# A change to a kernel

A Trainium2 kernel in raw Bass. Each change is traced through the code before it is run; then its result is given, and at the end why.

## The inputs

The reference program's inputs, by name, type and shape:

~~~text
L0_attn_a_x: float32 [1, 1024, 256]
L0_attn_a_W_in: float32 [256, 1344]
L0_attn_a_b_in: float32 [1344]
L0_attn_a_conv_w: float32 [4, 1, 768]
L0_attn_a_conv_b: float32 [768]
L0_attn_a_A_log: float32 [64]
L0_attn_a_dt_bias: float32 [64]
L0_attn_a_D_param: float32 [64]
L0_attn_a_norm_w: float32 [512]
L0_attn_a_W_out: float32 [512, 256]
L0_attn_a_b_out: float32 [256]
L0_attn_b_Wq: float32 [2048, 256]
L0_attn_b_Wk: float32 [512, 256]
L0_attn_b_Wv: float32 [512, 256]
L0_attn_b_Wo: float32 [256, 2048]
L0_ffn_ln_w: float32 [256]
L0_ffn_ff_ln_w: float32 [256]
L0_ffn_wq: float32 [256, 2048]
L0_ffn_wk: float32 [256, 512]
L0_ffn_wv: float32 [256, 512]
L0_ffn_wo: float32 [2048, 256]
L0_ffn_wg: float32 [256, 16]
L0_ffn_w1: float32 [16, 256, 256]
L0_ffn_w3: float32 [16, 256, 256]
L0_ffn_w2: float32 [16, 256, 256]
~~~

## The kernel

This version passes the check below. Parts that the changes do not touch are left out, as marked.

~~~python
from contextlib import ExitStack
import numpy as np
import concourse.bass as bass
from concourse import mybir
F32 = mybir.dt.float32
F32R = mybir.dt.float32r
BF16 = mybir.dt.bfloat16
U32 = mybir.dt.uint32
ALU = mybir.AluOpType
ACT = mybir.ActivationFunctionType
AX = mybir.AxisListType
P = 128
L = 1024
D = 256
NT = L // P
DK = D // P
HQ, HKV, HD = 32, 8, 64
G = HQ // HKV
GW = (G + 2) * HD
STEPS = HKV * NT
BODY = 2 * NT
NE, TOPK, HH = 16, 4, 256
INNER, DST, NH, HP, TAPS = 512, 128, 64, 8, 4
CH = 64
CONVD = INNER + 2 * DST
NX = CONVD // P
NZ = INNER // P
NEG = -1.0e30
def ax(ap, n):
    return ap.unsqueeze(1).broadcast_to([ap.shape[0], n, ap.shape[1]])
def bx(ap, n):
    return ap.unsqueeze(len(ap.shape)).broadcast_to(list(ap.shape) + [n])
class Core:
    def __init__(self, nc, ctx, dram):
        self.nc, self.ctx, self.dram = nc, ctx, dram
        self.sems, self.before = {}, {}
        self.phase = 0
        sb = self.sb
        self.x = sb("x_res", [P, NT, D])
        self.u = sb("u_res", [P, NT, D])
# ... lines 41 to 47 stand in the diff
        return (ctx or self.ctx).enter_context(self.nc.sbuf_tensor(name, shape, dt))
    def sem(self, name):
        if name not in self.sems:
            self.sems[name] = self.ctx.enter_context(self.nc.semaphore(name))
            self.before[self.sems[name]] = 0
        return self.sems[name]
    def count(self, sem, n, loop=None):
        if loop is None:
            assert n >= 1
            return self.before[sem] + n
        return loop[0] * loop[1] + (self.before[sem] + n)
    def own(self, sem):
        self.before[sem] += 1
        return self.before[sem]
    def done(self, counts):
        for sem, n in counts.items():
            self.before[sem] += n
def normalise(c, src, layer, rms_eps, w_cols, hT, dst, splits=None, exact=True):
    nc, count, own = c.nc, c.count, c.own
    with ExitStack() as ctx:
# ... lines 68 to 74 left out
        centred, squared, vard, rstdd, t0d, r2d = (
            c.sem(x) for x in ("nrm_centred", "nrm_squared", "nrm_var", "nrm_rstd", "nrm_t0", "nrm_r2"))
        normed, turned, evac, evac32 = (c.sem(x) for x in ("nrm_out", "nrm_turned", "nrm_evac", "nrm_evac32"))
        dve, pool = c.sem("dve_own"), c.sem("pool_own")
        banks = c.psum
        fused = layer and rms_eps is not None
        last_r = r2d if fused else rstdd
        with nc.Block() as block:
            @block.vector
            def _(v):
                if layer:
                    v.tensor_reduce(mean, src[:, :, :], AX.X, ALU.add).then_inc(dve, 1)
                    v.wait_ge(dve, own(dve))
                    v.tensor_scalar(mean, mean, 1.0 / D, None, ALU.mult).then_inc(dve, 1)
                    v.wait_ge(dve, own(dve))
                    v.tensor_tensor(cen[:, :, :], src[:, :, :], bx(mean, D), ALU.subtract).then_inc(centred, 1)
                v.wait_ge(squared, count(squared, 1))
                v.tensor_reduce(ssq, sq[:, :, :], AX.X, ALU.add).then_inc(dve, 1)
                v.wait_ge(dve, own(dve))
# ... lines 94 to 107 left out
                for k in range(DK):
                    v.tensor_tensor(hn[:, :, k * P:(k + 1) * P], cen[:, :, k * P:(k + 1) * P],
                                    bx(r2 if fused else rstd, P), ALU.mult).then_inc(normed, 1)
                if fused:
                    v.tensor_tensor(dst[:, :, :], cen[:, :, :], bx(rstd, D), ALU.mult)
                if splits:
                    hi, lo = splits
                    for b in range(2 * DK):
                        k, half = b // 2, b % 2
                        cols = slice(half * 512, half * 512 + 512)
# ... lines 118 to 121 left out
            def _(g):
                g.memset(st[:, 7, :], -0.5).then_inc(pool, 1)
                g.wait_ge(pool, own(pool))
# ... lines 125 to 130 left out
            def _(a):
# ... lines 132 to 134 left out
                for b in range(2 * DK):
                    k, half = b // 2, b % 2
                    cols = slice(half * 512, half * 512 + 512)
# ... lines 138 to 148 left out
            def _(t):
                for b in range(2 * DK):
                    k, half = b // 2, b % 2
                    t.wait_ge(normed, count(normed, k + 1))
                    for j in range(4):
                        ins = t.transpose(banks[:, b, j * P:(j + 1) * P],
                                          hn[:, half * 4 + j, k * P:(k + 1) * P], c.ident[:, :])
# ... lines 156 to 179 stand in the diff
        sb = lambda name, shape, dt=F32: c.sb(f"{name}{ph}", shape, dt, ctx)
# ... lines 181 to 407 stand in the diff
    with ExitStack() as ctx:
        ph = c.phase
        c.phase += 1
        sb = lambda name, shape, dt=F32: c.sb(f"{name}{ph}", shape, dt, ctx)
# ... lines 412 to 419 left out
        logits_done, ready, exps = (c.sem(x) for x in ("rt_logits", "rt_shifted", "rt_exp"))
        dve = c.sem("dve_own")
        iota = c.consts[:, 0:NE]
        with nc.Block() as block:
# ... lines 424 to 431 left out
            def _(a):
                a.wait_ge(ready, count(ready, 1))
                a.activation(ex[:, :, :], ex[:, :, :], ACT.Exp).then_inc(exps, 1)
            @block.vector
            def _(v):
                v.wait_ge(logits_done, count(logits_done, 1))
                v.tensor_copy(logits[:, :, :].rearrange("p t e -> p (t e)"), c.psum[:, 0, 0:NT * NE]).then_inc(dve, 1)
                v.wait_ge(dve, own(dve))
# ... lines 440 to 442 left out
                v.wait_ge(dve, own(dve))
# ... lines 444 to 446 left out
                v.wait_ge(dve, own(dve))
                v.tensor_copy(idxf[:, :, :], idx[:, :, :])
                v.tensor_tensor(ex[:, :, :], top[:, :, 0:TOPK], bx(top[:, :, 0], TOPK), ALU.subtract).then_inc(ready, 1)
                v.wait_ge(exps, count(exps, 1))
                v.tensor_reduce(den[:, :], ex[:, :, :], AX.X, ALU.add).then_inc(dve, 1)
                v.wait_ge(dve, own(dve))
# ... lines 453 to 470 left out
def experts(c, h_hi, h_lo, gates, w_dram, acc):
    nc, count, own = c.nc, c.count, c.own
    banks = c.psum
    names = ["mx_load", "mx_whi", "mx_wlo", "mx_a", "mx_tanh", "mx_t1", "mx_s", "mx_hi", "mx_lo", "mx_y", "mx_acc"]
    names[0:1] = ["mx_load0", "mx_load1"]
    load0, load1, whi_done, wlo_done, a_done, tanh_done, t1_done, s_done, hi_done, lo_done, y_done, acc_done = (
        c.sem(x) for x in names)
    loaded = (load0, load1)
    with ExitStack() as ctx:
        ph = c.phase
        c.phase += 1
        sb = lambda name, shape, dt=F32: c.sb(f"{name}{ph}", shape, dt, ctx)
# ... lines 483 to 496 left out
        def spans(eng, program, first):
            turns = NE // 2 - 2
            for q in range(-1, first):
                program(q, None)
            with eng.Fori(0, turns, 1) as it:
                for q in range(first, first + 4):
                    program(q, it)
            for q in range(first + 4 * turns, NH2):
                program(q, None)
        PASSES = ((0, 0), (0, 1), (1, 0))
        with nc.Block() as block:
# ... lines 508 to 520 left out
            def _(pe):
                def program(q, it):
# ... lines 523 to 554 left out
            def _(a):
# ... lines 556 to 560 left out
                def program(q, it):
                    if q < 0:
                        return split(0, None)
                    for m in range(2):
                        unit = 2 * q + m
                        a.wait_ge(a_done, count(a_done, unit + 1, lp(it, 8)))
                        if it is not None or unit >= 2:
                            a.wait_ge(t1_done, count(t1_done, unit - 1, lp(it, 8)))
                        a.activation(th[m][:, :], banks[:, 2 * m, :], ACT.Tanh, scale=0.5).then_inc(tanh_done, 1)
                        a.wait_ge(s_done, count(s_done, unit + 1, lp(it, 8)))
                        if it is not None or q >= 2:
                            a.wait_ge(y_done, count(y_done, 2 * (q - 1), lp(it, 8)))
                        a.activation(ahi[q % 2][:, m, :], s2[m][:, :], ACT.Copy).then_inc(hi_done, 1)
                    if q % 2 == 0 and (it is not None or q // 2 + 1 < NE):
                        split(q // 2 + 1, it)
                spans(a, program, 3)
            @block.vector
            def _(v):
                def program(q, it):
# ... lines 580 to 601 left out
                def add(p, it):
# ... lines 603 to 635 left out
        sb = lambda name, shape, dt=F32: c.sb("mb_" + name, shape, dt, ctx)
        self.hT = sb("hT", [P, DK, L])
        self.w_in = sb("w_in", [P, DK, 2 * INNER + 2 * DST + NH])
        self.w_out = sb("w_out", [P, NZ, D])
        self.cols = sb("cols", [P, 48])
# ... lines 641 to 660 left out
def mamba_front(c, m):
    nc, count, own = c.nc, c.count, c.own
    banks = c.psum
    with ExitStack() as ctx:
        sb = lambda name, shape, dt=F32: c.sb("mf_" + name, shape, dt, ctx)
# ... lines 666 to 829 left out
def mamba_scan(c, m):
    nc, count, own = c.nc, c.count, c.own
    banks = c.psum
    diag = banks[0:CH, 2:4, :].rearrange("p b n -> p (b n)")
    shared = banks[:, 7, :]
# ... lines 835 to 840 left out
    per = {s: 1 for s in (stage_done, xdb_done, xdr_done, g_done, gm_done, y1_done, y_done, t_done, yt_done, gz_done,
                          sq_done, out_done, var_done, pow_done, x_done)}
# ... lines 843 to 845 left out
    with ExitStack() as ctx:
        sb = lambda name, shape, dt=F32: c.sb("ms_" + name, shape, dt, ctx)
# ... lines 848 to 865 left out
        def real(n, it):
            return it is not None or 0 <= n < NT
        def at(sem, n, j=1, it=None):
            k = per[sem]
            return count(sem, k * n + j, None if it is None else (it, 2 * k))
        def tile(n, width, it):
            return slice(n * width, (n + 1) * width) if it is None else bass.ds(it * (2 * width) + n * width, width)
        def spans(eng, program):
            for n in (-1, 0, 1):
                program(n, None)
            with eng.Fori(0, NT // 2 - 2, 1) as it:
                for n in (2, 3):
                    program(n, it)
            for n in range(NT - 2, NT + 1):
                program(n, None)
        def back(n, g, k):
            return (n, g - k) if g >= k else (n - 1, g - k + NG)
        with nc.Block() as block:
            @block.tensor
            def _(pe):
                def step(n, it):
                    for g in range(NG):
# ... lines 888 to 940 left out
                        n2, g2 = back(n, g, 2)
# ... lines 942 to 955 left out
            def _(a):
                def step(n, it):
                    for g in range(NG):
# ... lines 959 to 975 left out
                        if real(n, it):
                            a.wait_ge(seg_done, at(seg_done, n, g + 1, it))
                            n2, g2 = back(n, g, 2)
# ... lines 979 to 989 left out
            def _(q):
# ... lines 991 to 994 left out
                def step(n, it):
                    for g in range(NG):
                        k, gk = (n, g + 2) if g + 2 < NG else (n + 1, g + 2 - NG)
                        if real(k, it):
                            if real(n, it):
                                q.wait_ge(seg_done, at(seg_done, n, g + 1, it))
                            d = (m.dA[:, 8 * NG * k + 8 * gk:8 * NG * k + 8 * gk + 8] if it is None
                                 else m.dA[:, bass.ds(it * (2 * NH) + (NH * k + 8 * gk), 8)])
                            q.tensor_tensor(rbuf[gk % 2][:, :, :], bx(d, CH), ax(m.within, 8), ALU.mult).then_inc(rb_done, 1)
                        if g == 6 and real(n - 1, it):
                            q.wait_ge(var_done, at(var_done, n - 1, 1, it))
                            q.wait_ge(init_done, count(init_done, 1))
                            q.tensor_tensor(var[:, 1:2], var[:, 0:1], var[:, 3:4], ALU.pow).then_inc(pow_done, 1)
                spans(q, step)
            @block.vector
            def _(v):
                def step(n, it):
                    for g in range(NG):
                        n1, g1 = back(n, g, 1)
# ... lines 1014 to 1092 left out
        counts = {s: k * NT for s, k in per.items()}
        counts[init_done] = 1
        c.done(counts)
class AttentionWeights:
# ... lines 1097 to 1099 left out
        self.rope = c.sb(name + "_rope", [P, 2, NT, HD], F32, ctx)
        self.loaded = c.ctx.enter_context(c.nc.semaphore(name + "_loaded"))
        self.dram = [dram[name + "_wqkv"], dram[name + "_wo"], dram[name + "_rope"]]
    def load(self, eng):
        wqkv, wo, rope = self.dram
        eng.dma_start(self.wqkv[:, :, :], wqkv.rearrange("(k p) n -> p k n", p=P)).then_inc(self.loaded, 16)
        eng.dma_start(self.wo[:, :, :], wo.rearrange("(k p) n -> p k n", p=P)).then_inc(self.loaded, 16)
        eng.dma_start(self.rope[:, :, :, :], rope).then_inc(self.loaded, 16)
    def arrived(self, eng):
        eng.wait_ge(self.loaded, 48)
# ... lines 1110 to 1118 left out
def hybrid_program(nc, d, out):
    with ExitStack() as ctx:
# ... lines 1121 to 1126 left out
        with ExitStack() as mctx:
            m = MambaMemory(c, mctx)
            with nc.Block() as block:
                @block.sync
                def _(sp):
                    sp.dma_start(c.x[:, :, :], d["x"].rearrange("(t p) d -> p t d", p=P)).then_inc(loads, 16)
                    sp.dma_start(c.ident[:, :], d["ident"]).then_inc(loads, 16)
                    sp.dma_start(c.consts[:, :], d["consts"]).then_inc(loads, 16)
                    sp.dma_start(m.w_in[:, :, :], d["w_in"].rearrange("(k p) n -> p k n", p=P)).then_inc(loads, 16)
                    sp.dma_start(m.cols[:, :], d["cols"]).then_inc(loads, 16)
# ... lines 1137 to 1139 left out
                    sp.dma_start(wg[:, :, :], d["wg"].rearrange("(k p) n -> p k n", p=P)).then_inc(loads, 16)
                    sp.dma_start(c.ln_cols[:, :, :], d["ln_cols"]).then_inc(loads, 16)
                    ffn.load(sp)
                @block.vector
                def _(v):
# ... lines 1145 to 1150 stand in the diff
        attn = AttentionWeights(c, ctx, "attn", d)
        hT = c.sb("hT", [P, DK, L])
        h_hi = c.sb("h_hi", [P, DK, L], F32R)
        h_lo = c.sb("h_lo", [P, DK, L], F32R)
        def feed_forward():
            normalise(c, c.x, True, 1e-5, c.ln_cols[:, 0, :], hT, c.u)
            attention(c, hT, ffn.wqkv, ffn.wo, ffn.rope, c.u)
            normalise(c, c.u, False, 1e-5, c.ln_cols[:, 1, :], hT, None, (h_hi, h_lo))
# ... lines 1159 to 1184 left out
def _scan_constants():
    t = np.arange(P)
    chunk, place = t // CH, t % CH
# ... lines 1188 to 1191 left out
    parts = [later, upto.reshape(P, -1), whole.reshape(P, -1), within, np.zeros((P, CH)), np.ones((P, CH))]
    return np.concatenate([np.asarray(p, np.float32) for p in parts], 1)
def kernel(**inputs):
# ... lines 1195 to 1198 left out
    cols = lambda v: v.reshape(-1, P).T
# ... lines 1200 to 1202 left out
    halves = np.concatenate([np.arange(0, HD, 2), np.arange(1, HD, 2)])
    turned = lambda w: w.T.reshape(D, -1, HD)[:, :, halves].reshape(D, -1)
    place = np.arange(P)
    e32 = np.arange(HD // 2, dtype=np.float32)
    arrays = {
# ... lines 1208 to 1214 stand in the diff
                                cols(np.repeat(a[A + "D_param"], HP)), cols(a[A + "norm_w"])], 1),
        "rows": np.concatenate([b_in[split_b:], a[A + "dt_bias"], a[A + "A_log"], a[A + "b_out"]]),
        "scan": _scan_constants(),
        "wg": a[F + "wg"],
        "ln_cols": np.stack([cols(a[F + "ln_w"]), cols(a[F + "ff_ln_w"])], 1),
        "ffn_wqkv": _grouped(a[F + "wq"], a[F + "wk"], a[F + "wv"]),
        "ffn_wo": a[F + "wo"],
        "ffn_rope": _rotary(np.float32(1.0) / np.float32(150000.0) ** (e32 / np.float32(HD // 2))),
# ... lines 1223 to 1237 left out
~~~

## The check

Each version is built for the chip and then run in the instruction-level simulator with its race detector on. The run must end, and the outputs must be finite and agree with the reference within bounds. A version can fail by a data race, a semaphore race, a deadlock, NaN or inf, wrong values, a read of memory that it has not written, or a refusal by the build. The simulator fills memory that was never written with NaN and refuses most reads of bytes that still belong to an earlier tile. The race detector takes semaphore waits and drains, with what follows from them, as order. Queue order serves between TensorE's matmuls and transposes, except in the row-tile case below; on another engine it does not order a compute instruction's write after an earlier compute instruction's read, whatever the distance. It also counts as data races, when nothing orders them, two engines on one PSUM bank and 32-partition quadrant, reads included; two matmuls from different row tiles of one tiling mode into one bank and quadrant; and two Pool instructions in which different Q7 cores both read or both write the same 16 partitions, the cores being counted from each operand's start partition. A wait on an engine's compute instruction covers its earlier compute instructions. Most reads of SBUF or PSUM bytes last written under another tensor's name are refused, padding included.

## Change 1, to the kernel above

~~~diff
--- before.py
+++ after.py
@@ -41,7 +41,8 @@
         self.ident = sb("ident", [P, P])
         self.ident16 = sb("ident16", [P, P], BF16)
         self.causal16 = sb("causal16", [P, P], BF16)
-        self.consts = sb("consts", [P, 256])
+        self.causalT16 = sb("causalT16", [P, G * P], BF16)
+        self.consts = sb("consts", [P, 3 * P])
         self.ln_cols = sb("ln_cols", [P, 2, DK])
         self.psum = ctx.enter_context(nc.psum_tensor("banks", [P, 8, 512], F32))
     def sb(self, name, shape, dt=F32, ctx=None):
@@ -156,24 +157,56 @@
                     ins.then_inc(turned, 1)
         c.done({centred: int(layer), squared: 1, vard: 1, rstdd: 1, t0d: int(fused), r2d: int(fused),
                 normed: DK, turned: 2 * DK, evac: 2 * DK, evac32: 2 * DK if splits else 0})
+def block_order(t, after):
+    units = [("max", u) for u in range(8 if after >= 4 else 4)]
+    side = [("out", 0), ("proj", 0), ("turn_q", 0), ("turn_k", 0)]
+    order = [("norm", 0)] + units[:2]
+    units = units[2:]
+    pv = 0
+    for j in range(t + 1):
+        order.append(("scores", j))
+        if j >= 2:
+            order.append(("pv", j - 2))
+            pv = j - 1
+        for queue in (units, side):
+            order += queue[:1]
+            del queue[:1]
+    while units or side:
+        for queue in (units, side):
+            order += queue[:1]
+            del queue[:1]
+    order += [("turn_b", 0)] + [("pv", j) for j in range(pv, t + 1)]
+    return order
 def attention(c, hT, wqkv, wo, rope, acc):
-    nc, count, own = c.nc, c.count, c.own
+    nc, count = c.nc, c.count
     banks = c.psum
-    s_of = lambda h: banks[:, 2 * (h % 2):2 * (h % 2) + 2, :].rearrange("p b n -> p (b n)")
-    pt = [banks[:, 4, :], banks[:, 5, :]]
-    shared, o_ps = banks[:, 6, :], banks[:, 7, 0:G * HD]
-    names = ["at_proj", "at_rope", "at_vcopy", "at_split", "at_qt", "at_qtev", "at_kt", "at_ktev", "at_ot",
-             "at_otev", "at_s", "at_max", "at_exp", "at_t0", "at_t1", "at_ev0", "at_ev1", "at_pv", "at_norm",
-             "at_op", "at_add", "at_rec", "at_sum", "at_hi"]
-    (proj_done, rope_done, v_copied, split_done, qt_done, qt_evac, kt_done, kt_evac, ot_done, ot_evac, s_done,
-     max_done, exp_done, t0_done, t1_done, ev0_done, ev1_done, pv_done, norm_done, op_done, add_done,
-     rec_done, sum_done, hi_done) = (c.sem(x) for x in names)
-    per_step = {s: 1 for s in (proj_done, rope_done, v_copied, split_done, qt_done, qt_evac, kt_done, kt_evac,
-                               ot_done, ot_evac, norm_done, op_done, add_done, rec_done, sum_done)}
-    per_step.update({s: 4 for s in (s_done, max_done, exp_done, t0_done, ev0_done, pv_done)})
-    per_step[hi_done] = 2
+    bank_b, bank_q = banks[:, 6, :], banks[:, 7, :]
+    names = ["at_proj", "at_rope", "at_vcopy", "at_sum", "at_hi", "at_split", "at_tq", "at_tqev", "at_tk", "at_tkev",
+             "at_mx", "at_mxred", "at_mhi", "at_mlo", "at_tb", "at_tbev", "at_s", "at_exp", "at_pv", "at_rec",
+             "at_norm", "at_op", "at_add", "at_ones", "at_comb"]
+    (proj_done, rope_done, v_copied, sum_done, hi_done, split_done, tq_done, tq_evac, tk_done, tk_evac, mx_done,
+     reduced, mhi_done, mlo_done, tb_done, tb_evac, s_done, exp_done, pv_done, rec_done, norm_done, op_done,
+     add_done, ones_done, combined) = (c.sem(x) for x in names)
+    per_tile = {s: [1] * NT for s in (proj_done, rope_done, v_copied, sum_done, hi_done, split_done, tq_done, tq_evac,
+                                      tk_done, tk_evac, mhi_done, mlo_done, tb_done, tb_evac, pv_done, rec_done,
+                                      norm_done, op_done, add_done, combined)}
+    per_tile.update({s: [t + 1 for t in range(NT)] for s in (s_done, exp_done)})
+    per_tile.update({s: [4 if t < 4 else 8 for t in range(NT)] for s in (mx_done, reduced)})
     wqkv_f = wqkv[:, :, :].rearrange("p k n -> p (k n)")
     wo_f = wo[:, :, :].rearrange("p k n -> p (k n)")
+    def at(sem, n, j=1, it=None):
+        per = per_tile[sem]
+        k = sum(per) * (n // NT) + sum(per[:n % NT]) + j
+        return count(sem, k, None if it is None else (it, 2 * sum(per)))
+    def real(n, it):
+        return it is not None or 0 <= n < STEPS
+    def cols(base, step, width, it):
+        return slice(base, base + width) if it is None else bass.ds(it * step + base, width)
+    def order_of(n):
+        return block_order(n % NT, (n + 1) % NT)
+    def block_index(n, j):
+        return (36 * (n // NT) + (n % NT) * (n % NT + 1) // 2 + j) % 72
+    FIRST, TURNS = 2, STEPS // BODY - 1
     with ExitStack() as ctx:
         ph = c.phase
         c.phase += 1
@@ -181,227 +214,258 @@
         ra = sb("rope_a", [P, 5, HD])
         rb = sb("rope_b", [P, 5, HD])
         rs = sb("rope_sum", [P, 5, HD])
-        qk = [sb(f"qk_parts{i}", [P, 6, P], F32R) for i in range(2)]
-        qT = [sb(f"qT{i}", [P, G, P], F32R) for i in range(2)]
-        kT = [sb(f"kT{i}", [P, 2, L], F32R) for i in range(2)]
-        vv = [sb(f"v{i}", [P, NT, HD]) for i in range(2)]
-        prob = [sb(f"prob{i}", [P, L]) for i in range(2)]
-        pT = [sb(f"pT{i}", [P, L]) for i in range(2)]
-        nmax = sb("nmax", [P, 4])
-        sums = sb("sums", [P, 2, G])
-        rec = sb("rec", [P, 2, G])
-        o_tok = sb("o_tok", [P, G, HD])
-        oT = sb("oT", [P, 2, P])
-        def real(n, it):
-            return it is not None or 0 <= n < STEPS
-        def at(sem, n, j=1, it=None):
-            k = per_step[sem]
-            return count(sem, k * n + j, None if it is None else (it, k * BODY))
-        def at_late(sem, n, h, it):
-            k = 16 * (n // NT) + 4 * (n % NT - 4) + h + 1
-            return count(sem, k, None if it is None else (it, 32))
-        def cols(base, step, width, it):
-            return slice(base, base + width) if it is None else bass.ds(it * step + base, width)
-        def spans(eng, program):
-            loops = STEPS // BODY - 1
-            for n in range(-2, 2):
-                program(n, None)
-            with eng.Fori(0, loops, 1) as it:
-                for n in range(2, 2 + BODY):
-                    program(n, it)
-            for n in range(2 + BODY * loops, STEPS + 1):
-                program(n, None)
-        def two_back(n, h):
-            return (n, h - 2) if h >= 2 else (n - 1, h + 2)
+        qa = [sb(f"q_hi{i}", [P, G, 2, HD], F32R) for i in range(2)]
+        qb = [sb(f"q_lo{i}", [P, G, P], F32R) for i in range(4)]
+        ka = [sb(f"k_parts{i}", [P, 2, HD], F32R) for i in range(2)]
+        qaT = [sb(f"qaT{i}", [P, G * P], F32R) for i in range(4)]
+        qbT = [sb(f"qbT{i}", [P, G * P], F32R) for i in range(2)]
+        kaT = [sb(f"kaT{i}", [P, L], F32R) for i in range(2)]
+        kbT = [sb(f"kbT{i}", [P, L], F32R) for i in range(2)]
+        vv = [sb(f"v{i}", [P, NT, P]) for i in range(2)]
+        pT = [sb(f"pT{i}", [P, G * P]) for i in range(3)]
+        nmax = sb("nmax", [P, G, 2])
+        ncomb = sb("nmax_row", [P, G])
+        rec = sb("rec", [HD, G, P])
+        oT = [sb(f"oT{i}", [P, 2, P]) for i in range(2)]
         with nc.Block() as block:
             @block.tensor
             def _(pe):
+                pe.wait_ge(ones_done, count(ones_done, 1))
                 def step(n, it):
-                    for h in range(G):
-                        n2, h2 = two_back(n, h)
-                        t2 = n2 % NT
-                        i2 = (4 * n2 + h2) % 2
-                        if real(n2, it):
-                            pe.wait_ge(exp_done, at(exp_done, n2, h2 + 1, it))
-                            for j in range(t2 + 1):
-                                ins = pe.transpose(pt[j // 4][:, (j % 4) * P:(j % 4 + 1) * P],
-                                                   prob[i2][:, j * P:(j + 1) * P], c.ident[:, :])
-                                if j == min(t2, 3):
-                                    ins.then_inc(t0_done, 1)
-                            if t2 >= 4:
-                                ins.then_inc(t1_done, 1)
-                        if real(n, it):
-                            t, par = n % NT, (n // NT) % 2
-                            if h == 0:
-                                pe.wait_ge(qt_evac, at(qt_evac, n, 1, it))
-                                pe.wait_ge(kt_evac, at(kt_evac, n, 1, it))
-                            s_ps, width = s_of(h), (t + 1) * P
-                            for lo in range(0, width, 512):
-                                hi = min(lo + 512, width)
-                                for part in range(2):
-                                    pe.matmul(s_ps[:, lo:hi], qT[n % 2][:, h, :], kT[par][:, part, lo:hi],
-                                              start=part == 0, stop=part == 1 and hi < width)
-                            pe.matmul(s_ps[:, width - P:width], c.ident16[:, :], c.causal16[:, :],
-                                      start=False, stop=True).then_inc(s_done, 1)
-                        if h == 0 and real(n + 2, it):
-                            m = n + 2
-                            t = m % NT
-                            if real(n - 2, it):
-                                pe.wait_ge(add_done, at(add_done, n - 2, 1, it))
-                            elif real(n + 1, it):
-                                pe.wait_ge(v_copied, at(v_copied, n + 1, 1, it))
-                            for k in range(DK):
-                                ins = pe.matmul(shared[:, 0:GW], hT[:, k, t * P:(t + 1) * P],
-                                                wqkv_f[:, cols(k * HKV * GW + (m // NT) * GW, 2 * GW, GW, it)],
-                                                start=k == 0, stop=k == DK - 1)
-                            ins.then_inc(proj_done, 1)
-                        if h == 1 and real(n + 1, it):
-                            if real(n + 2, it):
-                                pe.wait_ge(v_copied, at(v_copied, n + 2, 1, it))
-                            elif real(n - 2, it):
-                                pe.wait_ge(add_done, at(add_done, n - 2, 1, it))
-                            pe.wait_ge(split_done, at(split_done, n + 1, 1, it))
-                            for q in range(G):
-                                ins = pe.transpose(shared[:, q * P:(q + 1) * P],
-                                                   qk[(n + 1) % 2][:, q, :].bitcast(F32), c.ident[:, :])
-                            ins.then_inc(qt_done, 1)
-                        if h == 2:
-                            if real(n + 1, it):
-                                pe.wait_ge(qt_evac, at(qt_evac, n + 1, 1, it))
-                                for q in range(2):
-                                    ins = pe.transpose(shared[:, q * P:(q + 1) * P],
-                                                       qk[(n + 1) % 2][:, 4 + q, :].bitcast(F32), c.ident[:, :])
-                                ins.then_inc(kt_done, 1)
-                            if real(n - 1, it):
-                                if not real(n + 1, it) and real(n - 2, it):
-                                    pe.wait_ge(add_done, at(add_done, n - 2, 1, it))
-                                pe.wait_ge(norm_done, at(norm_done, n - 1, 1, it))
-                                for j in range(2):
-                                    ins = pe.transpose(shared[:, (2 + j) * P:(3 + j) * P],
-                                                       o_tok[:, 2 * j:2 * j + 2, :].rearrange("p h d -> p (h d)"),
-                                                       c.ident[:, :])
-                                ins.then_inc(ot_done, 1)
-                        if h == 3 and real(n - 1, it):
+                    t, par = n % NT, (n // NT) % 2
+                    for what, j in order_of(n):
+                        if what == "max" and real(n + 1, it):
+                            m, h = n + 1, j if (n + 1) % NT < 4 else j // 2
+                            tm = m % NT
+                            lo = 0 if tm < 4 else 512 * (j % 2)
+                            width = min(tm * P + P - lo, 512)
+                            diagonal = lo + width == tm * P + P
+                            if j == 0:
+                                pe.wait_ge(tq_evac, at(tq_evac, m, 1, it))
+                                pe.wait_ge(tk_evac, at(tk_evac, m, 1, it))
+                            if j >= 2 or real(m - 1, it):
+                                pe.wait_ge(reduced, at(reduced, m, j - 1, it))
+                            mm = pe.matmul(banks[:, j % 2, 0:width], qaT[m % 4][0:HD, h * P:(h + 1) * P],
+                                           kaT[(m // NT) % 2][0:HD, lo:lo + width], start=True, stop=not diagonal)
+                            if diagonal:
+                                mm = pe.matmul(banks[:, j % 2, width - P:width], c.ident16[:, :], c.causal16[:, :],
+                                               start=False, stop=True)
+                            mm.then_inc(mx_done, 1)
+                        if what == "scores" and real(n, it):
+                            b = block_index(n, j)
+                            if j == 0:
+                                pe.wait_ge(tb_evac, at(tb_evac, n, 1, it))
+                            if it is not None or n > 1 or b >= 2:
+                                pe.wait_ge(exp_done, at(exp_done, n, j - 1, it))
+                            s_ps = banks[:, 2 + b % 2, :]
+                            pe.matmul(s_ps, kaT[par][:, j * P:(j + 1) * P], qaT[n % 4][:, :], start=True, stop=False)
+                            mm = pe.matmul(s_ps, kbT[par][:, j * P:(j + 1) * P], qbT[n % 2][:, :],
+                                           start=False, stop=j < t)
+                            if j == t:
+                                mm = pe.matmul(s_ps, c.ident16[:, :], c.causalT16[:, :], start=False, stop=True)
+                            mm.then_inc(s_done, 1)
+                        if what == "pv" and real(n, it):
+                            if j == 0:
+                                pe.wait_ge(v_copied, at(v_copied, n, 1, it))
+                                if real(n - 2, it):
+                                    pe.wait_ge(norm_done, at(norm_done, n - 2, 1, it))
+                            pe.wait_ge(exp_done, at(exp_done, n, j + 1, it))
+                            mm = pe.matmul(banks[:, 4 + n % 2, :], vv[par][:, j, :], pT[block_index(n, j) % 3][:, :],
+                                           start=j == 0, stop=j == t)
+                            if j == t:
+                                mm.then_inc(pv_done, 1)
+                        if what == "out" and real(n - 1, it):
                             m = n - 1
                             if real(n + 1, it):
-                                pe.wait_ge(kt_evac, at(kt_evac, n + 1, 1, it))
-                            pe.wait_ge(ot_evac, at(ot_evac, m, 1, it))
-                            for j in range(2):
-                                ins = pe.matmul(shared[:, 0:D], oT[:, j, :],
-                                                wo_f[:, cols((2 * (m // NT) + j) * D, 4 * D, D, it)],
-                                                start=j == 0, stop=j == 1)
-                            ins.then_inc(op_done, 1)
-                        if real(n2, it):
-                            pe.wait_ge(ev0_done, at(ev0_done, n2, h2 + 1, it))
-                            if t2 >= 4:
-                                pe.wait_ge(ev1_done, at_late(ev1_done, n2, h2, it))
-                            if h2 == 0:
-                                pe.wait_ge(v_copied, at(v_copied, n2, 1, it))
-                                if real(n2 - 1, it):
-                                    pe.wait_ge(norm_done, at(norm_done, n2 - 1, 1, it))
-                            par = (n2 // NT) % 2
-                            for j in range(t2 + 1):
-                                ins = pe.matmul(o_ps[:, h2 * HD:(h2 + 1) * HD], pT[i2][:, j * P:(j + 1) * P],
-                                                vv[par][:, j, :], start=j == 0, stop=j == t2)
-                            ins.then_inc(pv_done, 1)
-                spans(pe, step)
+                                pe.wait_ge(tk_evac, at(tk_evac, n + 1, 1, it))
+                            elif real(m - 1, it):
+                                pe.wait_ge(add_done, at(add_done, m - 1, 1, it))
+                            pe.wait_ge(norm_done, at(norm_done, m, 1, it))
+                            for i in range(2):
+                                mm = pe.matmul(bank_q[:, 0:D], oT[m % 2][:, i, :],
+                                               wo_f[:, cols((2 * (m // NT) + i) * D, 4 * D, D, it)],
+                                               start=i == 0, stop=i == 1)
+                            mm.then_inc(op_done, 1)
+                        if what == "proj" and real(n + 3, it):
+                            m = n + 3
+                            tm = m % NT
+                            if real(n, it):
+                                pe.wait_ge(tb_evac, at(tb_evac, n, 1, it))
+                            if real(m - 1, it):
+                                pe.wait_ge(v_copied, at(v_copied, m - 1, 1, it))
+                            for k in range(DK):
+                                mm = pe.matmul(bank_b[:, 0:GW], hT[:, k, tm * P:(tm + 1) * P],
+                                               wqkv_f[:, cols(k * HKV * GW + (m // NT) * GW, 2 * GW, GW, it)],
+                                               start=k == 0, stop=k == DK - 1)
+                            mm.then_inc(proj_done, 1)
+                        if what == "turn_q" and real(n + 2, it):
+                            m = n + 2
+                            if real(n - 1, it):
+                                pe.wait_ge(add_done, at(add_done, n - 1, 1, it))
+                            elif real(n + 1, it):
+                                pe.wait_ge(tk_evac, at(tk_evac, n + 1, 1, it))
+                            pe.wait_ge(split_done, at(split_done, m, 1, it))
+                            for h in range(G):
+                                mm = pe.transpose(bank_q[:, h * P:(h + 1) * P],
+                                                  qa[m % 2][:, h, :, :].rearrange("p a d -> p (a d)").bitcast(F32),
+                                                  c.ident[:, :])
+                            mm.then_inc(tq_done, 1)
+                        if what == "turn_k" and real(n + 2, it):
+                            m = n + 2
+                            pe.wait_ge(tq_evac, at(tq_evac, m, 1, it))
+                            pe.transpose(bank_q[:, 0:P], ka[m % 2][:, :, :].rearrange("p a d -> p (a d)").bitcast(F32),
+                                         c.ident[:, :]).then_inc(tk_done, 1)
+                        if what == "turn_b" and real(n + 1, it):
+                            m = n + 1
+                            if real(n + 3, it):
+                                pe.wait_ge(v_copied, at(v_copied, n + 3, 1, it))
+                            else:
+                                pe.wait_ge(tb_evac, at(tb_evac, n, 1, it))
+                            pe.wait_ge(mlo_done, at(mlo_done, m, 1, it))
+                            for h in range(G):
+                                mm = pe.transpose(bank_b[:, h * P:(h + 1) * P], qb[m % 4][:, h, :].bitcast(F32),
+                                                  c.ident[:, :])
+                            mm.then_inc(tb_done, 1)
+                for n in range(-3, FIRST):
+                    step(n, None)
+                with pe.Fori(0, TURNS, 1) as it:
+                    for n in range(FIRST, FIRST + BODY):
+                        step(n, it)
+                for n in range(FIRST + BODY * TURNS, STEPS + 1):
+                    step(n, None)
             @block.scalar
             def _(a):
+                a.wait_ge(ones_done, count(ones_done, 1))
                 def step(n, it):
-                    for h in range(G):
-                        n2, h2 = two_back(n, h)
-                        if real(n2, it):
-                            a.wait_ge(t0_done, at(t0_done, n2, h2 + 1, it))
-                            width = min(n2 % NT + 1, 4) * P
-                            a.activation(pT[h2 % 2][:, 0:width], pt[0][:, 0:width], ACT.Copy).then_inc(ev0_done, 1)
-                        n1, h1 = (n, h - 1) if h else (n - 1, 3)
-                        if real(n1, it):
-                            width = (n1 % NT + 1) * P
-                            a.wait_ge(max_done, at(max_done, n1, h1 + 1, it))
-                            a.activation(prob[h1 % 2][:, 0:width], s_of(h1)[:, 0:width], ACT.Exp,
-                                         bias=nmax[:, h1:h1 + 1], scale=1.0,
-                                         accum_out=sums[:, n1 % 2, h1:h1 + 1]).then_inc(exp_done, 1)
-                        if h == 1 and real(n + 1, it):
-                            a.wait_ge(qt_done, at(qt_done, n + 1, 1, it))
-                            a.activation(qT[(n + 1) % 2][:, :, :].rearrange("p h n -> p (h n)"),
-                                         shared, ACT.Copy, scale=float(HD) ** -0.5).then_inc(qt_evac, 1)
-                        if h == 2 and real(n + 1, it):
-                            m = n + 1
-                            a.wait_ge(kt_done, at(kt_done, m, 1, it))
-                            if real(n - 1, it):
-                                a.wait_ge(ot_done, at(ot_done, n - 1, 1, it))
-                            a.activation(kT[(m // NT) % 2][:, :, (m % NT) * P:(m % NT + 1) * P],
-                                         shared[:, 0:2 * P].rearrange("p (a n) -> p a n", a=2), ACT.Copy).then_inc(kt_evac, 1)
-                        if h == 2 and real(n - 1, it):
-                            a.wait_ge(ot_done, at(ot_done, n - 1, 1, it))
-                            a.activation(oT[:, :, :].rearrange("p a n -> p (a n)"),
-                                         shared[:, 2 * P:4 * P], ACT.Copy).then_inc(ot_evac, 1)
-                spans(a, step)
+                    for what, j in order_of(n):
+                        if what == "scores" and real(n, it):
+                            b = block_index(n, j)
+                            a.wait_ge(s_done, at(s_done, n, j + 1, it))
+                            a.activation(pT[b % 3][:, :], banks[:, 2 + b % 2, :], ACT.Exp).then_inc(exp_done, 1)
+                        if what == "turn_q" and real(n + 2, it):
+                            a.wait_ge(tq_done, at(tq_done, n + 2, 1, it))
+                            a.activation(qaT[(n + 2) % 4][:, :], bank_q, ACT.Copy).then_inc(tq_evac, 1)
+                        if what == "turn_k" and real(n + 2, it):
+                            m = n + 2
+                            keys = slice((m % NT) * P, (m % NT + 1) * P)
+                            a.wait_ge(tk_done, at(tk_done, m, 1, it))
+                            a.activation(kaT[(m // NT) % 2][:, keys], bank_q[:, 0:P], ACT.Copy, scale=float(HD) ** -0.5)
+                            a.activation(kbT[(m // NT) % 2][0:HD, keys], bank_q[0:HD, 0:P], ACT.Copy,
+                                         scale=float(HD) ** -0.5).then_inc(tk_evac, 1)
+                        if what == "turn_b" and real(n + 1, it):
+                            a.wait_ge(tb_done, at(tb_done, n + 1, 1, it))
+                            a.activation(qbT[(n + 1) % 2][:, :], bank_b, ACT.Copy).then_inc(tb_evac, 1)
+                for n in range(-3, FIRST):
+                    step(n, None)
+                with a.Fori(0, TURNS, 1) as it:
+                    for n in range(FIRST, FIRST + BODY):
+                        step(n, it)
+                for n in range(FIRST + BODY * TURNS, STEPS + 1):
+                    step(n, None)
             @block.vector
             def _(v):
+                v.wait_ge(ones_done, count(ones_done, 1))
                 def step(n, it):
-                    for h in range(G):
-                        n2, h2 = two_back(n, h)
-                        if h == 2 and real(n - 1, it):
+                    for what, j in order_of(n):
+                        if what == "norm" and real(n - 1, it):
                             m = n - 1
-                            v.wait_ge(exp_done, at(exp_done, m, 4, it))
-                            v.reciprocal(rec[:, m % 2, :], sums[:, m % 2, :]).then_inc(rec_done, 1)
+                            o_ps = banks[:, 4 + m % 2, :].rearrange("p (h q) -> p h q", h=G)
+                            v.wait_ge(pv_done, at(pv_done, m, 1, it))
+                            if real(m - 1, it):
+                                v.wait_ge(norm_done, at(norm_done, m - 1, 1, it))
+                            v.reciprocal(rec[:, :, :], o_ps[HD:P, :, :]).then_inc(rec_done, 1)
                             v.wait_ge(rec_done, at(rec_done, m, 1, it))
-                            v.wait_ge(pv_done, at(pv_done, m, 4, it))
-                            v.tensor_tensor(o_tok[:, :, :], o_ps.rearrange("p (h d) -> p h d", h=G),
-                                            bx(rec[:, m % 2, :], HD), ALU.mult).then_inc(norm_done, 1)
-                        if real(n2, it) and n2 % NT >= 4:
-                            v.wait_ge(t1_done, at_late(t1_done, n2, h2, it))
-                            width = (n2 % NT - 3) * P
-                            v.tensor_copy(pT[h2 % 2][:, 512:512 + width], pt[1][:, 0:width]).then_inc(ev1_done, 1)
-                        if real(n, it):
-                            v.wait_ge(s_done, at(s_done, n, h + 1, it))
-                            v.tensor_reduce(nmax[:, h:h + 1], s_of(h)[:, 0:(n % NT + 1) * P],
-                                            AX.X, ALU.max, negate=True).then_inc(max_done, 1)
-                        if h == 0 and real(n + 2, it):
-                            m = n + 2
-                            t = m % NT
+                            for odd in range(2):
+                                ins = v.tensor_tensor(oT[m % 2][odd * HD:(odd + 1) * HD, :, :], o_ps[0:HD, odd:G:2, :],
+                                                      rec[:, odd:G:2, :], ALU.mult)
+                            ins.then_inc(norm_done, 1)
+                        if what == "max" and real(n + 1, it):
+                            m = n + 1
+                            tm = m % NT
+                            h, part = (j, 0) if tm < 4 else (j // 2, j % 2)
+                            width = min((tm + 1) * P - 512 * part, 512)
+                            v.wait_ge(mx_done, at(mx_done, m, j + 1, it))
+                            if j == 0 and real(m - 1, it):
+                                v.wait_ge(mlo_done, at(mlo_done, m - 1, 1, it))
+                            v.tensor_reduce(nmax[:, h, part:part + 1], banks[:, j % 2, 0:width], AX.X, ALU.max,
+                                            negate=True).then_inc(reduced, 1)
+                            if j == (3 if tm < 4 else 7):
+                                v.wait_ge(reduced, at(reduced, m, j + 1, it))
+                                row = nmax[:, :, 0]
+                                if tm >= 4:
+                                    row = ncomb[:, :]
+                                    v.tensor_tensor(row, nmax[:, :, 0], nmax[:, :, 1], ALU.min).then_inc(combined, 1)
+                                else:
+                                    row = ncomb[:, :]
+                                    v.tensor_copy(row, nmax[:, :, 0]).then_inc(combined, 1)
+                                v.wait_ge(combined, at(combined, m, 1, it))
+                                v.tensor_copy(qb[m % 4][:, :, HD], row).then_inc(mhi_done, 1)
+                                v.wait_ge(mhi_done, at(mhi_done, m, 1, it))
+                                v.wait_ge(split_done, at(split_done, m, 1, it))
+                                v.tensor_tensor(qb[m % 4][:, :, HD + 1], row, qb[m % 4][:, :, HD].bitcast(F32),
+                                                ALU.subtract).then_inc(mlo_done, 1)
+                        if what == "proj" and real(n + 3, it):
+                            m = n + 3
+                            tm = m % NT
                             v.wait_ge(proj_done, at(proj_done, m, 1, it))
                             if real(m - 1, it):
-                                v.wait_ge(hi_done, at(hi_done, m - 1, 2, it))
-                            qk_ps = shared[:, 0:5 * HD].rearrange("p (h d) -> p h d", h=5)
-                            v.tensor_tensor(ra[:, :, :], qk_ps, ax(rope[:, 0, t, :], 5), ALU.mult)
+                                v.wait_ge(hi_done, at(hi_done, m - 1, 1, it))
+                            qk_ps = bank_b[:, 0:5 * HD].rearrange("p (h d) -> p h d", h=5)
+                            v.tensor_tensor(ra[:, :, :], qk_ps, ax(rope[:, 0, tm, :], 5), ALU.mult)
                             v.tensor_tensor(rb[:, :, 0:HD // 2], qk_ps[:, :, HD // 2:HD],
-                                            ax(rope[:, 1, t, 0:HD // 2], 5), ALU.mult)
+                                            ax(rope[:, 1, tm, 0:HD // 2], 5), ALU.mult)
                             v.tensor_tensor(rb[:, :, HD // 2:HD], qk_ps[:, :, 0:HD // 2],
-                                            ax(rope[:, 1, t, HD // 2:HD], 5), ALU.mult).then_inc(rope_done, 1)
-                            v.tensor_copy(vv[(m // NT) % 2][:, t, :], shared[:, GW - HD:GW]).then_inc(v_copied, 1)
-                        if h == 3 and real(n - 1, it):
+                                            ax(rope[:, 1, tm, HD // 2:HD], 5), ALU.mult).then_inc(rope_done, 1)
+                            v.tensor_copy(vv[(m // NT) % 2][:, tm, 0:HD], bank_b[:, GW - HD:GW]).then_inc(v_copied, 1)
+                        if what == "out" and real(n - 1, it):
                             m = n - 1
                             v.wait_ge(op_done, at(op_done, m, 1, it))
-                            v.tensor_tensor(acc[:, m % NT, :], acc[:, m % NT, :], shared[:, 0:D], ALU.add).then_inc(add_done, 1)
-                spans(v, step)
+                            v.tensor_tensor(acc[:, m % NT, :], acc[:, m % NT, :], bank_q[:, 0:D], ALU.add)\
+                                .then_inc(add_done, 1)
+                for n in range(-3, FIRST):
+                    step(n, None)
+                with v.Fori(0, TURNS, 1) as it:
+                    for n in range(FIRST, FIRST + BODY):
+                        step(n, it)
+                for n in range(FIRST + BODY * TURNS, STEPS + 1):
+                    step(n, None)
             @block.gpsimd
             def _(g):
+                for i in range(2):
+                    g.memset(vv[i][:, :, HD:P], 1.0)
+                    g.memset(kbT[i][HD:P, :].bitcast(F32), 1.0)
+                for i in range(4):
+                    ins = g.memset(qb[i][:, :, HD:P].bitcast(F32), 0.0)
+                ins.then_inc(ones_done, 1)
                 def step(n, it):
-                    if real(n + 2, it):
-                        m = n + 2
-                        parts = qk[m % 2]
+                    if real(n + 3, it):
+                        m = n + 3
                         g.wait_ge(rope_done, at(rope_done, m, 1, it))
                         if real(m - 2, it):
-                            g.wait_ge(kt_done, at(kt_done, m - 2, 1, it))
+                            g.wait_ge(tk_done, at(tk_done, m - 2, 1, it))
+                        if real(m - 4, it):
+                            g.wait_ge(tb_done, at(tb_done, m - 4, 1, it))
                         if real(m - 1, it):
                             g.wait_ge(split_done, at(split_done, m - 1, 1, it))
+                        hi_q, hi_k = qa[m % 2], ka[m % 2]
                         g.tensor_tensor(rs[:, :, :], ra[:, :, :], rb[:, :, :], ALU.add).then_inc(sum_done, 1)
-                        g.tensor_tensor(parts[:, 0:4, 0:HD], ra[:, 0:4, :], rb[:, 0:4, :], ALU.add).then_inc(hi_done, 1)
-                        g.tensor_tensor(parts[:, 4, :].rearrange("p (a d) -> p a d", a=2),
-                                        ax(ra[:, 4, :], 2), ax(rb[:, 4, :], 2), ALU.add).then_inc(hi_done, 1)
-                        g.wait_ge(sum_done, at(sum_done, m, 1, it))
-                        g.wait_ge(hi_done, at(hi_done, m, 2, it))
-                        g.tensor_tensor(parts[:, 0:4, HD:P], rs[:, 0:4, :], parts[:, 0:4, 0:HD].bitcast(F32),
-                                        ALU.subtract)
-                        g.tensor_tensor(parts[:, 5, :].rearrange("p (a d) -> p a d", a=2),
-                                        ax(rs[:, 4, :], 2),
-                                        parts[:, 4, :].rearrange("p (a d) -> p a d", a=2).bitcast(F32),
+                        g.tensor_tensor(hi_k[:, 0, :], ra[:, 4, :], rb[:, 4, :], ALU.add)
+                        g.tensor_tensor(hi_q[:, :, :, :], ra[:, 0:G, :].unsqueeze(2).broadcast_to([P, G, 2, HD]),
+                                        rb[:, 0:G, :].unsqueeze(2).broadcast_to([P, G, 2, HD]), ALU.add)\
+                            .then_inc(hi_done, 1)
+                        g.wait_ge(hi_done, at(hi_done, m, 1, it))
+                        g.tensor_tensor(hi_k[:, 1, :], rs[:, 4, :], hi_k[:, 0, :].bitcast(F32), ALU.subtract)
+                        g.tensor_tensor(qb[m % 4][:, :, 0:HD], rs[:, 0:G, :], hi_q[:, :, 0, :].bitcast(F32),
                                         ALU.subtract).then_inc(split_done, 1)
-                spans(g, step)
-        counts = {s: k * STEPS for s, k in per_step.items()}
-        counts.update({t1_done: 16 * HKV, ev1_done: 16 * HKV})
+                for n in range(-3, FIRST):
+                    step(n, None)
+                with g.Fori(0, TURNS, 1) as it:
+                    for n in range(FIRST, FIRST + BODY):
+                        step(n, it)
+                for n in range(FIRST + BODY * TURNS, STEPS + 1):
+                    step(n, None)
+        counts = {s: sum(per) * HKV for s, per in per_tile.items()}
+        counts[ones_done] = 1
         c.done(counts)
 def router(c, hT, wg, gates):
     nc, count, own = c.nc, c.count, c.own
@@ -1145,6 +1209,7 @@
                     v.wait_ge(loads, 160)
                     v.tensor_copy(c.ident16[:, :], c.ident[:, :])
                     v.tensor_copy(c.causal16[:, :], c.consts[:, P:2 * P])
+                    v.tensor_copy(c.causalT16[:, :].rearrange("p (h q) -> p h q", h=G), ax(c.consts[:, 2 * P:3 * P], G))
             normalise(c, c.x, True, None, None, m.hT, c.u)
             mamba_front(c, m)
             mamba_scan(c, m)
@@ -1208,7 +1273,8 @@
         "x": a[A + "x"].reshape(L, D),
         "ident": np.eye(P, dtype=np.float32),
         "consts": np.concatenate([np.tile(np.arange(P, dtype=np.float32), (P, 1)),
-                                  np.where(place[:, None] >= place[None, :], 0.0, NEG).astype(np.float32)], 1),
+                                  np.where(place[:, None] >= place[None, :], 0.0, NEG).astype(np.float32),
+                                  np.where(place[:, None] <= place[None, :], 0.0, NEG).astype(np.float32)], 1),
         "w_in": a[A + "W_in"],
         "w_out": a[A + "W_out"],
         "cols": np.concatenate([cols(b_in[:split_b]), taps, cols(a[A + "conv_b"]),
~~~

### Trace

1. Hunks in order.
- `Core`: adds `causalT16` [P, 512] bf16; `consts` grows to 384 columns.
- `block_order` is new: the order of norm, max, scores, pv, out, proj, turn_q, turn_k, turn_b in a step.
- Head of `attention`: banks 0/1 max, 2/3 scores, 4/5 pv, 6 `bank_b`, 7 `bank_q`; new semaphores counted by `per_tile` and `at`.
- Tiles `qa`, `qb`, `ka`, `qaT`, `qbT`, `kaT`, `kbT`, `vv` [P, NT, P], `pT`×3, `nmax`, `ncomb`, `rec` [64, 4, 128], `oT`×2; all four engine programs are rewritten, with Pool memsets signalled by `ones_done`.
- Loader: one DVE copy into `causalT16`.
- Host: a third block, a mask, in `consts`.

2. Order. `block_order(0, 1)` gives norm, max0, max1, scores0, max2, out, max3, proj, turn_q, turn_k, turn_b, pv0. For t=7 (`after`=0): norm, max0, max1, s0, max2, out, s1, max3, proj, s2, pv0, turn_q, s3, pv1, turn_k, s4, pv2, on to s7, pv5, turn_b, pv6, pv7. All engines walk the same list.

3. Loop counts. STEPS=64, BODY=16, TURNS=3. The loop covers n=2..49 and the tail 50..64. Inside the loop `real` is always true; the reach is n+3−4 = 1 at the low end, n−2 = 0, and n+3 = 52. `at` advances by `2*sum(per)` per turn, which is 16 tiles. `block_index` advances 72 per turn, divisible by 2 and 3, so bank and `pT` choices repeat. Widths: GW=384, which fits a bank.

4. Zero counts. `count` asserts n ≥ 1 outside loops. Max j=0, m=1: k = 4 − 1 = 3. Max at m=0 waits only for j ≥ 2, k = 1. Scores n=0: b=0, no wait. n=1, j=0: b=1, no wait; j=1: b=2, k = 1+0 = 1, the exp of block 0, same bank 2. n=2, j=0 in the loop: k = 3 − 1 = 2, block 1, bank 3 as b=3. No assert fires.

5. Prologue progress. n=−3: proj(0), rope, Pool split(0). n=−2: proj(1) waits `v_copied`(0); turn_q(0), turn_k(0). n=−1 (t=7 order): max(0), proj(2), turn_q(1), turn_k(1), turn_b(0) waits `v_copied`(2) and `mlo_done`(0), both produced by DVE earlier in that step. Pool(m) waits `tk_done`(m−2) from step m−4 and `tb_done`(m−4) from step m−5. Each wait points backward in the common order, so no cycle appears.

6. Banks 6 and 7. proj(n+3) waits `tb_evac`(n), the ACT read of turn_b in step n−1; turn_b waits `v_copied`(n+3), the last DVE read of bank 6. At n=−1, proj(2) follows only `v_copied`(1), and no turn_b came before. Bank 7: out waits `tk_evac`(n+1), turn_q waits `add_done`(n−1), turn_k waits `tq_evac`. At n=62, out(61) waits `tk_evac`(63), from step 61, whose turn_q waited `add_done`(60). Then the `elif` chains out on `add_done`. Closed.

7. Is `pT[b % 3]` rewritten under a pv read? exp(b) waits `s_done`(b). pv(b−3) is issued on PE before scores(b): within a tile pv(j−3) follows scores(j−1), and the trailing pvs end the earlier step. The wait covers earlier PE instructions. Banks 4/5: pv(n) waits `norm_done`(n−2).

8. Key and value buffers. `kaT[par]` keys of tile m are written after `tk_done`(m), step m−2; the old group of that parity ended eight tiles earlier. `qaT[m%4]` and `qbT[m%2]` likewise follow `tq_done` and `tb_done`; scores(n−1) precede turn_b(n+1) on PE. `vv` copy follows `proj_done`.

9. Pool chain. `sum_done` is no longer waited on. `g.wait_ge(hi_done, ...)` is on the third add, and a wait covers earlier instructions, so `rs` and `hi_k[:, 0]` are ordered. `ra`/`rb` rewrite: DVE waits `hi_done`(m−1). `rs` rewrite: `split_done`(m−1). `qb` columns 0:64 for m wait `tb_done`(m−4). The Pool memsets write `qb[:, :, 64:128]`, disjoint from 0:64.

10. Pool memsets: do different Q7 cores write the same 16 partitions? `g.memset(kbT[i][HD:P, :]...)` starts at partition 64; counted from the operand's start, cores 0–3 write partitions 64–127. The neighbouring `g.memset(vv[i][:, :, HD:P], 1.0)` and the `qb` memsets start at partition 0, where cores 4–7 write partitions 64–127. No wait or increment stands between these eight memsets. The tensors differ, but the check's rule is worded over the same 16 partitions written by different cores in two Pool instructions. Read as worded, partitions 64–79 are written by core 4 in the `vv` memset and by core 0 in the `kbT` memset with nothing ordering them. The Trainium skill, GPSIMD Engine Reference, states that consecutive Pool instructions are no barrier between cores. The bytes do not overlap, so the finding depends on the rule needing partitions only; its "both read" clause suggests that it concerns the port and not the bytes. A probable race, at the first instructions of the first `attention` call.

11. DVE neighbours. `nmax` for j=0 waits `mlo_done`(m−1), which covers the `min`/copy read; `ncomb` is covered by the same wait. `rec` rewrite waits `norm_done`(m−1). `oT[m%2]` rewrite against out(m−2): norm(m) at step m+1 follows the DVE wait on `op_done`(m−2) in step m−1. `qb[m%4]` columns 64, 65: turn_b(m−4) precedes `mx_done`(m) on PE. `split_done` is waited on by DVE too, at a count of single ordered increments.

12. Operand legality. `v.reciprocal(rec, o_ps[HD:P])` reads PSUM partitions 64–127 into SBUF 0–63; the multiply has one PSUM input and one SBUF input, both from partition 0, with output at 0 or 64. The two-SBUF-input rule is not touched. Max matmuls contract over partitions 0:64 in float32r, and the diagonal mask matmul with `ident16` over 128 rows accumulates into the same bank. These differ in tiling mode, and all 64-row matmuls use row tile 0, so the row-tile rule is not met. `kbT` and `qb` feed float32r matmuls or F32 transposes after memsets through `.bitcast(F32)`; on whether a float32r operand may have such a writer the Trainium skill does not say, so nothing is built on it.

13. First writes. `kbT` rows 0:64 by ACT per key tile, rows 64:128 by memset; `qb` fully written before turn_b; `vv` ones columns by memset; PE, ACT and DVE wait `ones_done`, on the last memset. `causalT16` is written after `loads` 160; the `consts` declaration in DRAM is left out.

14. Values. `qaT` rows are [hi, hi], `kaT` rows [hi, lo]/8, giving q_hi·k/8. `qbT` rows are [q_lo, −max_hi, −max_lo, zeros] against [k_hi/8, ones]. The mask keeps key ≤ query. Rows 64:128 of pv hold the sums. `oT` puts head 2i+odd at rows odd·64 in slot i, as the old transpose did. The values agree.

15. Space. New per-partition bytes: `qa` 4096, `qb` 8192, `ka` 1024, `qaT` 8192, `qbT` 4096, `kaT` 8192, `kbT` 8192, `vv` 8192, `pT` 6144, `rec` 2048, `oT` 2048, about 60 KiB against about 49 KiB before. The total cannot be formed from the printed lines.

16. Weighing. Semaphore counts, bank hand-overs, first writes and values close. Build refusals for space or float32r writers are possible but not shown. The one open fault is step 10: `kbT[i][HD:P, :]` memsets run unwaited among memsets starting at partition 0, on every schedule, as soon as `attention` starts. The forecast is a data race between those Pool memsets.

Verdict before the run: it fails with a data race (chance of passing: 35 in 100).

### Result

The version failed with a data race.

~~~text
RaceCondition: Serialization hazard (Pool instruction with Q7 core 4 writing SBUF partitions 64-79 then Pool instruction with Q7 core 0 writing SBUF partitions 64-79): the earlier instruction is Pool instruction #96 and engine Pool is only synchronized with Pool instructions through #95 when the current instruction issues; two Q7 cores both reading, or both writing, the same 16 SBUF partitions at the same time can corrupt data and hang the Pool engine (seen on trn2 hardware). Make the Pool engine wait for the earlier instruction's completion before it issues the current one.
Earlier instruction:
I-7216 :  PL Memset out=[dt.float32@v02_set+64:[[1024, 128], [128, 8], [1, 64]]] mode=Const constant=1065353216 
Current instruction:
I-7217 :  PL Memset out=[dt.float32@kbT02_set+65536:[[1024, 64], [1, 1024]]] mode=Const constant=1065353216 
~~~

## Trying a fix

Step 10 found this fault: #96 is the memset of `vv[0]`, with core 4 on partitions 64-79, and the current instruction is the `kbT[0][HD:P, :]` memset, with core 0 there. Starting both `kbT` memsets at partition 0 aligns the cores of all eight memsets, both neighbours included.

~~~diff
--- before.py
+++ after.py
@@ -434,5 +434,5 @@
                 for i in range(2):
                     g.memset(vv[i][:, :, HD:P], 1.0)
-                    g.memset(kbT[i][HD:P, :].bitcast(F32), 1.0)
+                    g.memset(kbT[i][:, :].bitcast(F32), 1.0)
                 for i in range(4):
                     ins = g.memset(qb[i][:, :, HD:P].bitcast(F32), 0.0)
~~~

All eight memsets now start at partition 0, so each core keeps its own 16 partitions without a wait. Rows 0:64 of `kbT` gain a Pool write, but ACT overwrites them only after `ones_done`, whose increment on the last memset covers the earlier ones. No count or space changes. The remaining risk is a fault in the rewritten pipeline that this early stop hid; the traced hand-overs of banks and buffers otherwise close. Chance of passing: 82 in 100.

The patched version passed the check.

The run confirms that the race between the memsets is gone and that it hid no other fault the check finds; the patched version was not run on a chip. The patch cures the fault: all eight memsets start at partition 0, with no wait added. It gives up no part of the change and no overlap. Its price is a redundant write of 1.0 into rows 0:64 of both `kbT` tiles, which ACT overwrites.

## Why change 1 failed

The deciding rule comes from the check and the message: two Q7 cores writing the same 16 partitions need a wait or an explicit drain between them, even on different tensors. Before the change, every Pool operand in `attention` started at partition 0, so each core kept to its own partitions.

The message reports corruption and hangs seen on trn2. The Trainium skill, GPSIMD Engine Reference, agrees that consecutive Pool instructions are no barrier between cores. This kernel was not run on a chip.

The trace in hindsight. Step 10 decided it, naming the pair of memsets, the cores and the partitions. Its count of eight memsets is right: 2 × 2 + 4 = 8.

The sizes listed in step 15 add to 60416 bytes, which is 59 KiB, so its "about 60 KiB" is slightly high. The removed tile lines give 49232 bytes, about 48 KiB, where it says 49. One sentence of step 2 is false: "All engines walk the same list." PE, ACT and DVE walk `order_of(n)`, but the Pool `step` does not; it only tests `real(n + 3, it)` and splits tile n+3. Nothing later rests on it, since step 5 follows Pool's waits separately.

The first result settles step 10's doubt: shared partitions suffice, overlapping bytes are not needed. The build accepted the space (step 15) and the memsets through `.bitcast(F32)` (step 12), which the patched version keeps on Pool. Step 13 left open the `consts` declaration in DRAM, which is not printed; the pass shows no fault there.

To carry over. When a change adds or alters Pool compute instructions, compare the start partitions of the operands of any two that have no wait between them. Where different starts put different Q7 cores on the same 16 partitions, as starts of 0 and 64 do here on partitions 64-127, and both instructions write, or both read, those partitions, a wait or an explicit drain is needed between them, even on different tensors. A common start partition, where the extra rows may be written, or a move to another engine serves as well.
